# A change to a kernel

A Trainium2 kernel in raw Bass. Each change is traced through the code before it is run; then its result is given, and at the end why.

## The inputs

From the reference program:

~~~python
kernel_name = 'mk_perceiver_d2_seqx_r4_c86b9d'
~~~

The reference program's inputs, by name, type and shape:

~~~text
x: float32 [32, 64, 256]
ctx_768: float32 [32, 256, 192]
mask_BxS2_bk0: bool [32, 256]
L0_xattn_W_q: float32 [256, 512]
L0_xattn_W_k: float32 [192, 512]
L0_xattn_W_v: float32 [192, 512]
L0_xattn_W_o: float32 [512, 256]
L0_xattn_b_o: float32 [256]
L0_attn_wq: float32 [256, 256]
L0_attn_wk_a: float32 [64, 256]
L0_attn_wk_b: float32 [256, 64]
L0_attn_wv_a: float32 [64, 256]
L0_attn_wv_b: float32 [256, 64]
L0_attn_wo: float32 [256, 256]
L0_ffn_weight: float32 [256, 256]
L0_ffn_ln_gamma: float32 [256]
L0_ffn_ln_beta: float32 [256]
L1_xattn_Wq: float32 [256, 256]
L1_xattn_bq: float32 [256]
L1_xattn_Wk: float32 [256, 192]
L1_xattn_bk: float32 [256]
L1_xattn_Wv: float32 [256, 192]
L1_xattn_bv: float32 [256]
L1_xattn_Wo: float32 [256, 256]
L1_xattn_bo: float32 [256]
L1_attn_ln_scale: float32 [256]
L1_attn_ln_bias: float32 [256]
L1_attn_W_hidden: float32 [256, 1024]
L1_attn_b_hidden: float32 [1024]
L1_attn_W_qk: float32 [256, 128]
L1_attn_b_qk: float32 [128]
L1_attn_os_weight: float32 [2, 128]
L1_attn_os_bias: float32 [2, 128]
L1_attn_W_out: float32 [512, 256]
L1_attn_b_out: float32 [256]
L1_ffn_router_w: float32 [160, 256]
L1_ffn_expert_bias: float32 [160]
L1_ffn_w_gate: float32 [160, 128, 256]
L1_ffn_w_down: float32 [160, 256, 128]
L1_ffn_w_gate_shared: float32 [128, 256]
L1_ffn_w_down_shared: float32 [256, 128]
~~~

## The kernel

This version passes the check below. Parts that the changes do not touch are left out, as marked.

~~~python
from contextlib import ExitStack
from math import sqrt
import numpy as np
import concourse.bass as bass
from concourse import mybir
F32 = mybir.dt.float32
I32 = mybir.dt.int32
U32 = mybir.dt.uint32
U8 = mybir.dt.uint8
ALU = mybir.AluOpType
ACT = mybir.ActivationFunctionType
AX = mybir.AxisListType
P = 128
BATCHES, SEQ, DIM = 32, 64, 256
CTX, CDIM = 256, 192
TILES = BATCHES * SEQ // P
H0, D0 = 8, 64
H1, D1 = 16, 16
TOKENS = BATCHES * SEQ
EXPERTS, TOPK, INTER = 160, 8, 128
PAGE = 64
SLOTS = 32
DEEP = SLOTS // 8
PAIRS = TOKENS * TOPK
TURNS = -(-((PAIRS + EXPERTS * (PAGE - 1)) // PAGE) // SLOTS)
PAGES = SLOTS * TURNS
BLOCKS = PAGES // 2
DOUBLES = BLOCKS // 2
UNITS = DOUBLES // 2
AT_SP = 2
ROWS = PAGES * PAGE
CHUNKS = -(-PAGES // P)
PAGE_BITS = 9
NEAR = 4
WIDE = 272
NEG = -3.4028234663852886e38
PERIOD1, PERIOD2 = 26.0, 59.06
ORDER1 = {
    "keys": (-120.86, -12.67, -5.84, 0.77, 1.21),
    "rotate": (1.42, 1.43, 2.09, 2.31),
    "queries": (-28.31, -25.67, -24.35, -14.65, -13.55, -8.04, -6.94, -1.43),
    "keys_out": (0.55, 0.99, 4.74, 5.62),
    "attend": (8.92, 9.81),
    "unit0": (10.25, 10.69, 21.48, 23.47),
    "unit1": (11.79, 15.53, 18.84, 19.50),
    "unit2": (13.55, 16.64, 25.23, 27.87),
    "unit3": (13.77, 18.62, 22.14, 22.36),
    "gather": (21.92, 30.30, 35.58, 37.57, 38.67, 39.99, 40.43, 42.42),
    "latent": (43.30, 43.52, 46.38, 47.26, 47.70, 48.81, 49.91, 50.13, 50.35, 50.79, 51.67),
    "half0": (54.53, 55.42, 56.52, 57.18, 58.28, 58.94, 61.36),
    "clearing": (84.50, 107.19, 129.01, 149.72, 172.86, 196.87, 220.23, 242.04, 267.16, 289.64, 311.89, 332.60, 355.74, 379.31, 402.89, 424.70),
    "half1": (54.97, 57.84, 58.06, 58.72, 59.38, 60.48, 62.03),
    "project": (59.60, 59.82, 62.47, 62.91, 65.11, 66.21, 66.65, 67.09, 67.97, 69.08),
    "prepare": (68.19, 70.18, 70.40, 73.04, 75.03, 75.25),
    "keys_values": (357.94, 431.75, 436.82, 438.58, 441.45, 442.10, 442.11, 446.96, 461.28, 505.13),
    "contexts": (-117.99, 28.75, 30.08),
    "contexts_out": (29.86, 31.40, 34.26),
}
ORDER2 = {
    "keys_values": (-42.97, 143.67, 151.25, 161.85, 162.60, 166.38, 166.39, 173.20, 177.37, 180.02),
    "stage_c": (114.52, 117.55, 127.77, 129.67, 132.32, 132.70, 137.62, 139.13, 139.89, 142.92, 147.84),
    "scores0": (180.40,),
    "softmax2": (181.53, 186.46, 213.71, 216.36),
    "softmax1": (180.78, 184.94, 191.00, 197.81),
    "softmax0": (179.26, 184.56, 204.63, 209.93),
    "softmax3": (182.29, 193.65, 201.22, 208.41),
    "mix": (189.48, 212.96, 220.53, 223.94, 227.72, 229.61, 231.51, 231.89, 238.70),
    "softmax4": (196.30, 199.71, 218.26, 219.01),
    "scores1": (192.51,),
    "softmax5": (197.43, 205.38, 207.28, 212.20),
    "softmax7": (200.84, 209.55, 214.85, 224.69),
    "softmax6": (205.76, 217.12, 222.04, 228.10),
    "stage_e": (236.81, 253.84, 259.14, 262.55, 270.12, 271.64, 274.29, 275.80, 276.56, 276.94, 278.45, 278.83, 279.21, 281.86, 282.62, 283.37, 284.13, 286.40, 287.92, 288.30, 290.19, 292.84, 293.97, 295.11, 303.44),
    "stage_f": (300.79, 301.55, 302.30, 304.20, 305.71, 307.23, 311.01, 316.69, 320.48, 322.37, 332.59, 339.41, 343.95, 346.60, 352.28, 376.51, 377.64, 388.62, 391.27, 410.58),
    "count_pages": (333.73,),
    "common_in": (963.70, 1108.32, 1171.92, 1185.18, 1357.43, 1441.86, 1506.98, 1604.65),
    "order_pages": (1289.67, 1305.95, 1428.23, 1450.95, 1555.44, 1588.75),
    "common_turn": (1123.84, 1140.50, 1153.75, 1198.05, 1293.83, 1305.19, 1328.28, 1356.68),
    "common_up": (1135.58, 1151.48, 1276.42, 1326.01, 1338.13, 1352.13, 1481.23, 1489.18),
    "common_down": (1189.72, 1215.84, 1371.44, 1418.39, 1491.45, 1532.34, 1620.55, 1625.48),
    "common_out": (1199.18, 1316.55, 1327.15, 1449.43, 1463.44, 1477.83, 1636.08, 1782.97),
}
class Chain:
    def __init__(self, nc, ctx, eng, name):
        self.eng, self.sem, self.n = eng, ctx.enter_context(nc.semaphore(name)), 0
    def link(self, ins):
        self.n += 1
        ins.then_inc(self.sem, 1)
        self.eng.wait_ge(self.sem, self.n)
    def reset(self):
        if self.n:
            self.eng.sem_clear(self.sem)
        self.n = 0
def constants():
    ident = np.eye(P, dtype=np.float32)
    inv = 1.0 / 10000.0 ** (np.arange(0, D1, 2, dtype=np.float32) / D1)
    ang = np.arange(H1, dtype=np.float32)[:, None] * inv[None, :].astype(np.float32)
    rope = np.stack([np.cos(ang), np.sin(ang)]).astype(np.float32).reshape(1, 2 * P)
    return {
        "c_ident": ident, "c_head": (np.arange(P)[:, None] // D1 % 2 == np.arange(2)[None, :]).astype(np.float32), "c_rope": rope,
        "c_half": (np.arange(P)[:, None] // 64 == np.arange(2)[None, :]).astype(np.float32).repeat(D1, axis=1),
        "c_tri": np.triu(np.ones((P, P), np.float32), 1),
        "c_ones": np.ones((P, P), np.float32),
        "c_page": np.arange(CHUNKS * P, dtype=np.float32).reshape(CHUNKS, P).T,
        "c_pages": np.arange(PAGES, dtype=np.float32)[None, :],
        "c_owner": np.where(np.arange(EXPERTS) < EXPERTS - 1, 1.0, 1.0 - EXPERTS).astype(np.float32)[None, :],
        "c_pairs": ((np.arange(TILES)[None, :, None] * P + np.arange(P)[:, None, None]) * TOPK
                    + np.arange(TOPK)[None, None, :]).astype(np.uint32).reshape(P, TILES * TOPK),
    }
def bc(ap, axis, n):
    shape = list(ap.shape)
    shape[axis] = n
    return ap.broadcast_to(shape)
def phase2_weights(a, sb):
    loads = []
    def const(dst, src):
        loads.append((dst, src))
    def weights(name, rows, cols, p=P):
        w = sb(name, [p, rows // p, cols])
        const(w[:, :, :], a[name].rearrange("(c p) n -> p c n", p=p))
        return w
    def spread(name, n):
        w = sb(name, [P, n])
        const(w[:, :], bc(a[name].rearrange("(a n) -> a n", a=1), 0, P))
        return w
    def column(name, n):
        w = sb(name, [P, n])
        const(w[:, :], a[name])
        return w
    wf = weights("wf", DIM, DIM)
# ... lines 131 to 154 left out
    def __init__(self, nc, sem, name, plan):
        self.name, self.plan = name, plan
        self.sem = {e: sem(f"{name}_{e}") for e in ("pe", "dve", "act", "pool")}
        self.per, self.at = plan.get(name, ({e: 0 for e in self.sem}, {}))
        self.n, self.seen = {}, {}
    def done(self, i, e, ins, event):
        n = self.n.setdefault(i, {k: 0 for k in self.sem})
        n[e] += 1
        assert self.at.get(event, (e, n[e])) == (e, n[e]) and not any(v[e] for k, v in self.n.items() if k > i), (self.name, event, i)
        self.seen[event] = (e, n[e])
        self.plan[self.name] = (n, self.seen)
        ins.then_inc(self.sem[e], 1)
    def wait(self, eng, events, i):
        if i >= 0:
            e, k = max(self.at.get(event, ("pe", 1)) for event in ([events] if isinstance(events, str) else events))
            eng.wait_ge(self.sem[e], i * self.per[e] + k)
def weave(parts, order):
    due = []
    for start, name, part in parts:
        next(part)
        due.append([start + order[name][0], len(due), start, part, 0, order[name]])
    while due:
        due.sort()
        first = due[0]
        if next(first[3], due) is due:
            due.remove(first)
        else:
            first[4] += 1
            first[0] = max(first[0], first[2] + first[5][first[4]])
def later_keys(nc, a, G, D, bank, cT, kT, vv, weights, s_ctx):
    pe, act, sp = nc.tensor, nc.scalar, nc.sync
    wka, wkb, wva, wvb, bkd = weights
    def keys_values(i, banks_free=None):
# ... lines 188 to 225 left out
def phase2(nc, a, turns, keys_values, routes, rings, sem, bank, X, XN, ident, small, dchain, pool_waits, resident, kT, vv, qs, qb, bg2, sc):
    tops, rates, spots, table, xs_d, xf_d = routes
    ex, pT, xw, slot_id, w, xgT, (hidden, h), s_rows, s_table, s_w = rings
    pe, dve, act, pool, sp = nc.tensor, nc.vector, nc.scalar, nc.gpsimd, nc.sync
    ph = ExitStack()
    with ph:
        def sb(name, shape, dt=F32):
            return ph.enter_context(nc.sbuf_tensor(name, shape, dt))
        def pair(name, shape, dt=F32):
            return [sb(f"{name}{z}", shape, dt) for z in range(2)]
# ... lines 236 to 250 left out
        both = sb("bothC", [P, 512])
# ... lines 252 to 270 left out
        before = pair("before", [P, EXPERTS])
# ... lines 272 to 288 left out
        pool.memset(origin[:, :], 1.0).then_inc(s_set, 1)
        pool.memset(counts[:, :, :], 0.0).then_inc(s_set, 1)
        pool.memset(ends[1][:, :], 0.0).then_inc(s_set, 1)
        for z in range(2):
            pool.memset(xw[z][:, :, DIM:WIDE], 0.0).then_inc(s_set, 1)
        last_row = pool.to_reg(ROWS - 1)
        pe.transpose(bank[6][0:1, 0:P], sc[:, 7:8], ident[:, :]).then_inc(s_max, 1)
        dve.memset(ones_e[:, :], 1.0).then_inc(s_set, 1)
        dve.memset(lift[:, :], -1.0).then_inc(s_set, 1)
        dve.wait_ge(s_max, 1)
        dve.tensor_reduce(sc[0:1, 3:4], bank[6][0:1, 0:P], AX.X, ALU.max).then_inc(s_max, 1)
        pe.wait_ge(s_max, 2)
        pe.matmul(bank[7][:, 0:1], ones[0:1, 0, :], sc[0:1, 3:4], start=True, stop=True).then_inc(s_max, 1)
        dve.wait_ge(s_max, 3)
        link(dve.tensor_copy(sc[:, 2:3], bank[7][:, 0:1]))
        link(dve.reciprocal(sc[:, 3:4], sc[:, 2:3]))
        dve.tensor_scalar(sc[:, 5:6], sc[:, 2:3], float(np.float32(128.0 - 1e-5)) / 128, None, ALU.mult)
        link(dve.tensor_scalar(sc[:, 3:4], sc[:, 3:4], 128.0, None, ALU.mult))
        dve.tensor_scalar(sc[:, 4:5], sc[:, 2:3], sc[:, 1:2], 1.0 / 128, ALU.mult, ALU.mult)
        link(dve.tensor_scalar(sc[:, 6:7], sc[:, 5:6], -1.0, None, ALU.mult))
        dve.tensor_tensor(sc[:, 4:5], sc[:, 4:5], sc[:, 3:4], ALU.mult).then_inc(s_set, 1)
        for e in (pe, dve, pool):
            e.wait_ge(s_set, 11)
        dchain.reset()
        C, D, E, F, R, G = turns
        V, W, Y = (Count(nc, sem, n) for n in ("common_turn", "common_up", "common_down"))
        def halves(b):
            return b[:, 0:2 * P].rearrange("p (c n) -> p c n", c=2)
        def mean_var(S, i, st, x, name, scale=1.0, shift=1e-5):
            link(dve.bn_stats(st[:, 0:6], x))
            link(dve.bn_aggr(st[:, 6:8], st[:, 0:6]))
            S.done(i, "dve", dve.tensor_scalar(st[:, 8:9], st[:, 7:8], scale, shift, ALU.mult, ALU.add), name)
        def power(st):
            return pool.tensor_tensor(st[:, 9:10], st[:, 8:9], small[:, 0:1], ALU.pow)
        def stage_c(i):
            z = i % 2
            yield
            C.wait(pe, "qx", i - 1)
            D.wait(pe, "norm", i - 2)
            for c in range(2):
                last = pe.transpose(bank[4][:, c * P:(c + 1) * P], XN[:, i, c * P:(c + 1) * P], ident[:, :])
            C.done(i, "pe", last, "xqT")
            yield
            C.wait(dve, "xqT", i)
            C.wait(dve, "yc", i - 1)
            C.done(i, "dve", dve.tensor_scalar(xqT[:, :, :], halves(bank[4]), sc[:, 5:6], sc[:, 6:7], ALU.min, ALU.max), "xqTe")
            yield
            C.wait(pe, "xqTe", i)
            for c in range(2):
                last = pe.matmul(bank[4][:, DIM:512], xqT[:, c, :], tern[:, c, :], start=(c == 0), stop=(c == 1))
            C.done(i, "pe", last, "yc")
            yield
            C.wait(dve, "yc", i)
            C.wait(dve, "xb", i - 1)
            C.done(i, "dve", dve.scalar_tensor_tensor(out=x3[:, :], in0=bank[4][:, DIM:512], scalar=sc[:, 4:5], in1=X[:, i, :],
                                                      op0=ALU.mult, op1=ALU.add), "x3")
            C.wait(dve, "x3", i)
            mean_var(C, i, stC, x3[:, :], "var")
            yield
            C.wait(pool, "var", i)
            C.done(i, "pool", power(stC), "rstd")
            yield
            C.wait(dve, "rstd", i)
            C.wait(dve, "xnT", i - 1)
            C.done(i, "dve", dve.tensor_scalar(xnC[:, :], x3[:, :], stC[:, 6:7], stC[:, 9:10], ALU.subtract, ALU.mult), "xn")
            yield
            E.wait(pool, "x4", i - 2)
            C.wait(pool, "x3", i)
            C.done(i, "pool", pool.tensor_tensor(xbC[z][:, :], x3[:, :], bod[:, :], ALU.add), "xb")
            yield
            C.wait(pe, "xn", i)
            for c in range(2):
                last = pe.transpose(bank[4][:, c * P:(c + 1) * P], xnC[:, c * P:(c + 1) * P], ident[:, :])
            C.done(i, "pe", last, "xnT")
            yield
            C.wait(act, "xnT", i)
            C.wait(act, "q", i - 1)
            C.done(i, "act", act.copy(xT[:, :, :], halves(bank[4])), "xT")
            yield
            C.wait(pe, "xT", i)
            C.wait(pe, "x3", i)
            for m in range(2):
                for c in range(2):
                    last = pe.matmul(bank[4][:, DIM + m * P:DIM + (m + 1) * P], wqd[:, c, m * P:(m + 1) * P], xT[:, c, :],
                                     start=(c == 0), stop=(c == 1))
            C.done(i, "pe", last, "q")
            yield
            C.wait(act, "q", i)
            D.wait(act, "s1", i - 2)
            for m in range(2):
                src = bank[4][:, DIM + m * P:DIM + (m + 1) * P].rearrange("p (b t) -> p b t", b=2)
                for h in range(2):
                    last = act.activation(qx[z][:, m, :, h, :], src, ACT.Identity, bias=qb[:, m, h:h + 1], scale=qs[:, h:h + 1])
            C.done(i, "act", last, "qx")
        def scores(i, m):
            z = i % 2
            yield
            if m == 0:
                C.wait(pe, "qx", i)
                for name in ("k0e", "k1e", "v0e", "v1e"):
                    G.wait(pe, name, i)
            for b in range(2):
                for hp in range(4):
                    if m and b == 0:
                        D.wait(pe, f"e{hp}", i)
                    rows = slice(32 * hp, 32 * hp + 32)
                    last = pe.matmul(bank[hp][:, 256 * b:256 * b + 256], qx[z][rows, m, b, :, :].rearrange("p h t -> p (h t)"),
                                     kT[z][rows, m, 256 * b:256 * b + 256], start=True, stop=True)
            D.done(i, "pe", last, f"s{m}")
        def softmax(i, u):
            m, hp, bk = u // 4, u % 4, bank[4 + u % 2]
            yield
            D.wait(dve, f"s{m}", i)
            D.wait(dve, f"e{u}", i - 1)
            D.done(i, "dve", dve.tensor_reduce(nm[:, u, :], bank[hp][:, :].rearrange("p (b n) -> p b n", b=2), AX.X, ALU.max, negate=True), f"m{u}")
            yield
            D.wait(act, f"m{u}", i)
            D.wait(act, f"pT{u}", i - 1)
# ... lines 407 to 420 left out
            for q in range(4):
                last = pe.transpose(bk[:, q * P:(q + 1) * P], ex[:, u, q * P:(q + 1) * P], ident[:, :])
            D.done(i, "pe", last, f"pT{u}")
            yield
# ... lines 425 to 428 left out
        def mix(i):
# ... lines 430 to 446 left out
            for m in range(2):
                for b in range(2):
                    last = pe.transpose(bank[5][:, (2 * m + b) * P:(2 * m + b + 1) * P], recx[:, m, b, :], ident[:, :])
            D.done(i, "pe", last, "recT")
            yield
# ... lines 452 to 483 left out
        def stage_e(j):
# ... lines 485 to 511 left out
            for c in range(2):
                last = pe.transpose(bank[6][:, c * P:(c + 1) * P], xnE[:, 1, c * P:(c + 1) * P], ident[:, :])
            E.done(j, "pe", last, "xnT")
            yield
# ... lines 516 to 622 left out
        def grow(j):
            R.wait(pool, "spot", j)
            R.wait(pool, "ids", j - 1)
            pool.tensor_scalar(grown[:, 0, :], need[:, :], float(PAGE), None, ALU.mult)
            step(pool.tensor_tensor(grown[:, 1, :], more[:, :], fresh[:, 1, :], ALU.mult))
            pool.tensor_tensor(room[:, :], room[:, :], grown[:, 0, :], ALU.add)
            pool.tensor_tensor(lift[:, :], lift[:, :], grown[:, 0, :], ALU.add)
            R.done(j, "pool", pool.tensor_tensor(origin[:, :], origin[:, :], grown[:, 1, :], ALU.add), "grown")
        def stage_f(j):
# ... lines 632 to 635 left out
            for c in range(2):
                last = pe.transpose(bank[7][:, c * P:(c + 1) * P], xw[z][:, 0, c * P:(c + 1) * P], ident[:, :])
            F.done(j, "pe", last, "xfT")
            yield
# ... lines 640 to 709 left out
        def count_pages(j):
            yield
            few, many = P * TOPK * j // PAGE, (P * TOPK * (j + 1) + EXPERTS * (PAGE - 1)) // PAGE
            unsure = [c for c in range(CHUNKS) if P * (c + 1) > few and P * c < many]
            for n, c in enumerate(unsure):
                last = dve.scalar_tensor_tensor(out=(late[:, :], spot[:, 0, :])[n % 2], in0=ends[j % 2][:, 1:], scalar=page[:, c:c + 1],
                                                in1=owner[:, :] if j < TILES - 1 else ones_e[:, :], op0=ALU.is_le, op1=ALU.mult, accum_out=counts[:, c, j:j + 1])
                if n % 2 and c < unsure[-1]:
                    link(last)
            R.done(j, "dve", last, "counted")
            R.wait(dve, "counted", j)
        def order_pages():
# ... lines 722 to 734 left out
            for c in range(CHUNKS):
                last = pe.matmul(bank[7][:, c * P:(c + 1) * P], bc(keys[:, 0, c:c + 1], 1, P), ident[:, :], start=True, stop=True)
            last.then_inc(s_pages, 1)
            yield
# ... lines 739 to 769 left out
        def common_in():
            for n in range(TILES // 2):
                yield
                if n == 0:
                    D.wait(sp, [f"pT{u}" for u in range(8)], TILES - 1)
                V.wait(sp, "pe", n - 3)
                for z in range(2):
                    sp.wait_ge(s_xf[z], (n + 1) * 16)
                sp.dma_start(ex[:, 5 + n % 3, :].rearrange("p (g n) -> p g n", g=2), xf_d.rearrange("(q g p) n -> q p g n", g=2, p=P)[n]).then_inc(s_common[n % 3], 16)
        def common_turn():
            for n in range(TILES // 2):
# ... lines 781 to 785 left out
                for z in range(2):
                    for c in range(2):
                        last = pe.transpose(bank[n % 2][:, c * DIM + z * P:c * DIM + (z + 1) * P], ex[:, 5 + n % 3, z * DIM + c * P:z * DIM + (c + 1) * P], ident[:, :])
                V.done("pe", last)
                V.wait(act, "pe", n)
                W.wait(act, "pe", n - 2)
                V.done("act", act.copy(ex[:, n % 2, :], bank[n % 2][:, :]))
        def common_up():
            for n in range(TILES // 2):
                yield
                V.wait(pe, "act", n)
                W.wait(pe, "act", n - 2)
                for c in range(2):
                    last = pe.matmul(bank[2 + n % 2][:, 0:DIM], wgs[:, c, :], ex[:, n % 2, c * DIM:(c + 1) * DIM], start=(c == 0), stop=(c == 1))
                W.done("pe", last)
                W.wait(act, "pe", n)
                Y.wait(act, "pe", n - 2)
                W.done("act", act.activation(ex[:, 4, n % 2 * DIM:n % 2 * DIM + DIM], bank[2 + n % 2][:, 0:DIM], ACT.Silu))
        def common_down():
            for n in range(TILES // 2):
                yield
                if n == 0:
                    D.wait(pe, "norm", TILES - 1)
                    E.wait(pe, ("x4", "x5"), TILES - 1)
                W.wait(pe, "act", n)
                Y.wait(pe, "dve", n - 3)
                for z in range(2):
                    at = n % 2 * DIM + z * P
                    last = pe.matmul(bank[4 + n % 3][:, z * DIM:(z + 1) * DIM], ex[:, 4, at:at + P], wds[:, 0, :], start=True, stop=True)
                Y.done("pe", last)
        def common_out():
            for n in range(TILES // 2):
                yield
                Y.wait(dve, "pe", n)
                Y.done("dve", dve.tensor_tensor(X[:, 2 * n:2 * n + 2, :], bank[4 + n % 3][:, :].rearrange("p (g n) -> p g n", g=2), X[:, 2 * n:2 * n + 2, :], ALU.add))
# ... lines 821 to 833 left out
    def __init__(self, nc, sem, name):
        self.sem = {e: sem(f"{name}_{e}") for e in ("pe", "dve", "act")}
    def done(self, e, ins):
        ins.then_inc(self.sem[e], 1)
    def wait(self, eng, e, b):
        if b >= 0:
            eng.wait_ge(self.sem[e], b + 1)
def load_numbers(nc, engine, words, m, n):
    return nc.values_load_multi_w_load_instructions(words[0:1, 8 * m:8 * m + n], engines=[engine])[1]
def load_weights(nc, a, which, m, w, s_w):
    for k in range(8):
        nc.sync.dma_start(w[m % DEEP * 8 + k], a["wexp"][bass.ds(which[k], 1)].rearrange("a p n -> (a p) n"),
                          bounds_check="skip_entire_dma").then_inc(s_w[m % DEEP], 16)
def experts(nc, a, sem, bank, ident, table, xs_d, y_d, X, tops, rates, spots, wts, spare, rings, dchain, out):
    pe, dve, act, pool, sp = nc.tensor, nc.vector, nc.scalar, nc.gpsimd, nc.sync
    FLIP, DOWN, AHEAD, WEIGHED, EARLY = 1, 2, 4, 12, 3
    FETCHED, RESULTS, HELD = 16, 6, 2
    ex, pT, xw, slot_id, w, xgT, (hidden, h), s_rows, s_table, s_w = rings
    ph = ExitStack()
    with ph:
        xg = ph.enter_context(nc.sbuf_tensor("xg", [P, FETCHED, 2, WIDE], F32))
        y = ph.enter_context(nc.sbuf_tensor("y", [P, RESULTS, 2, DIM], F32))
        zw = ph.enter_context(nc.sbuf_tensor("zw", [P, TILES, TOPK], F32))
        total = ph.enter_context(nc.sbuf_tensor("total", [P, 4, TILES], F32))
        junk = ph.enter_context(nc.sbuf_tensor("junk", [P, 2, EXPERTS], F32))
# ... lines 859 to 864 left out
        T, U, V, D = (Count(nc, sem, n) for n in ("turn", "up", "flip", "down"))
# ... lines 866 to 868 left out
        def room_for(queue, m):
            for gone in range(2 * m - FETCHED, 2 * m + 2 - FETCHED):
                if gone >= 0:
                    queue.wait_ge(s_y[gone % RESULTS], (gone // RESULTS + 1) * 32)
                    T.wait(queue, "pe", gone)
        def fetch(queue, m, g, half, page):
            queue.dma_start(xg[half * PAGE:(half + 1) * PAGE, (2 * m + g // 2) % FETCHED, g % 2, :], pages[bass.ds(page, 1)].rearrange("a p n -> (a p) n"),
                            bounds_check="skip_entire_dma").then_inc(s_g[m % (FETCHED // 2)], 16)
        def at_sp(m):
            return 4 if m < EARLY else AT_SP
        def rows_sp(m):
            page = load_numbers(nc, mybir.EngineType.SP, table[1], m, 4)
            room_for(sp, m)
            for k in range(at_sp(m)):
                fetch(sp, m, k // 2, k % 2, page[k])
        def load(m):
            which = load_numbers(nc, mybir.EngineType.SP, table[0], m, 8)
            D.wait(sp, "pe", 2 * (m - DEEP) + 1)
            load_weights(nc, a, which, m, w, s_w)
        def rows_act(m):
            page = load_numbers(nc, mybir.EngineType.Activation, table[1], m, 8)
            room_for(act, m)
            for k in range(at_sp(m), 8):
                fetch(act, m, k // 2, k % 2, page[k])
        def turn(m):
            pe.wait_ge(s_g[m % (FETCHED // 2)], (m // (FETCHED // 2) + 1) * 128)
            for d in (2 * m, 2 * m + 1):
                bk = bank[d % 2]
                T.wait(pe, "dve", d - 2)
                for c in range(2):
                    for g in range(2):
                        last = pe.transpose(bk[:, (2 * c + g) * P:(2 * c + g + 1) * P], xg[:, d % FETCHED, g, c * P:(c + 1) * P], ident[:, :])
                T.done("pe", last)
                T.wait(dve, "pe", d)
                U.wait(dve, "pe", m - HELD)
                T.done("dve", dve.tensor_copy(xgT[d % 4], bk[:, :]))
# ... lines 905 to 919 left out
        def flip(m):
            bk = bank[4 + m % 2]
            U.wait(pe, "act", m)
            V.wait(pe, "dve", m - 2)
            for g in range(4):
                last = pe.transpose(bk[:, g * P:(g + 1) * P], hidden[m % HELD][:, g * P:(g + 1) * P], ident[:, :])
            V.done("pe", last)
            V.wait(dve, "pe", m)
            D.wait(dve, "pe", 2 * (m - HELD) + 1)
            V.done("dve", dve.tensor_copy(h[m % HELD], bk[:, :]))
        def down(m):
            V.wait(pe, "dve", m)
            for d in (2 * m, 2 * m + 1):
                bk, n = bank[6 + d % 2], d % RESULTS
                D.wait(pe, "dve", d - 2)
                for g in range(2):
                    for half in range(2):
                        at = (2 * (d % 2) + g) * P + half * PAGE
                        last = pe.matmul(bk[half * PAGE:(half + 1) * PAGE, g * DIM:(g + 1) * DIM], h[m % HELD][:, at:at + PAGE],
                                         w[m % DEEP * 8 + 4 * (d % 2) + 2 * g + half][:, DIM:2 * DIM], start=True, stop=True)
                D.done("pe", last)
                D.wait(dve, "pe", d)
                if d >= RESULTS:
                    dve.wait_ge(s_y[n], d // RESULTS * 32)
                D.done("dve", dve.tensor_copy(y[:, n, :, :].rearrange("p g n -> p (g n)"), bk[:, :]))
                D.wait(pool, "dve", d)
                for g in range(2):
                    who = xg[:, d % FETCHED, g, DIM:DIM + 1].bitcast(U32)
                    pool.indirect_dma_start(out=y_d, out_offset=bass.IndirectOffsetOnAxis(ap=who, axis=0), in_=y[:, n, g, :],
                                            in_offset=None, bounds_check=last_pair, oob_is_err=False).then_inc(s_y[n], 16)
        def weigh(b):
            t, k = divmod(b, WEIGHED)
            if t >= TILES:
                return
            if k == 0:
                link(dve.tensor_scalar(rates[:, t, :], rates[:, t, :], -3.0e38, None, ALU.max))
            if k < TOPK:
                last = dve.scalar_tensor_tensor(out=junk[:, k % 2, :], in0=spots[:, t, :], scalar=tops[:, t, k:k + 1], in1=rates[:, t, :],
                                                op0=ALU.is_equal, op1=ALU.mult, accum_out=zw[:, t, k:k + 1])
                if k % 2:
                    link(last)
                if (t, k) == (TILES - 1, TOPK - 1):
                    link(dve.reciprocal(zw[:, :, :], zw[:, :, :]))
                    link(dve.tensor_reduce(total[:, 0, :], zw[:, :, :], AX.X, ALU.add))
                    link(dve.tensor_scalar(total[:, 1, :], total[:, 0, :], -1.0, 1e-9, ALU.mult, ALU.add))
                    link(dve.reciprocal(total[:, 2, :], total[:, 1, :]))
                    link(dve.tensor_scalar(total[:, 3, :], total[:, 2, :], -2.5, None, ALU.mult))
                    dve.tensor_tensor(wts[:, :, :], zw[:, :, :], bc(total[:, 3, :].rearrange("p (t o) -> p t o", o=1), 2, TOPK),
                                      ALU.mult).then_inc(s_wts, 1)
        def spread(n):
            if n == 0:
                act.wait_ge(s_wts, 1)
                D.wait(act, "pe", DOUBLES - 1)
            t, k = diags[n // TOPK], n % TOPK
            act.activation(diag[n], ident[:, :], ACT.Copy, scale=wts[:, t, k:k + 1]).then_inc(s_diag, 1)
        for z in range(2):
            sp.wait_ge(s_rows[z], 16 * TOPK * TILES // 2)
            act.wait_ge(s_rows[z], 16 * TOPK * TILES // 2)
        for m in range(EARLY):
            rows_act(m)
        rows_sp(0)
        for m in range(UNITS):
            load(m)
            if m + 1 < UNITS:
                rows_sp(m + 1)
        for m in range(UNITS + DOWN):
            if m < UNITS:
                turn(m)
            if DOWN <= m:
                down(m - DOWN)
            if FLIP <= m < UNITS + FLIP:
                flip(m - FLIP)
            if m < UNITS:
                up(m)
                for n in range(min(2 * m + EARLY, m + AHEAD), min(2 * m + 2 + EARLY, m + 1 + AHEAD, UNITS)):
                    rows_act(n)
                for b in range(4 * m, 4 * m + 4):
                    weigh(b)
        g = [xg[:, 4 * z:4 * z + 4, :, :].rearrange("p d g n -> p (d g n)")[:, 0:TOPK * DIM] for z in range(4)]
        g += [buf[:, 4 * z:4 * z + 4, :].rearrange("p u n -> p (u n)") for buf in (ex, pT) for z in range(2)]
        RING = len(g)
        g = [v.rearrange("p (k n) -> p k n", k=TOPK) for v in g]
        s_row, used = s_w, [TURNS * 128] * DEEP + [0] * (RING - DEEP)
        s_sum = [sem(f"s_sum{z}") for z in range(2)]
        s_mix, s_copy, s_late, s_joined = sem("s_mix"), sem("s_copy"), sem("s_late_rows"), sem("s_joined")
        mine = y_d.rearrange("(t p k) n -> t p k n", t=TILES, p=P)
        outs = out.rearrange("(t p) n -> t p n", p=P)
        place = {t: sums[:t].count(sums[t]) for t in range(TILES)}
        for queue in (sp, act):
            for n in range(RESULTS):
                queue.wait_ge(s_y[n], 32 * ((DOUBLES - n - 1) // RESULTS + 1))
        for t in range(TILES):
            gone = t - RING
            if gone >= 0:
                if sums[gone] == "p":
                    sp.wait_ge(s_mix, place[gone] + 1)
                else:
                    sp.wait_ge(s_sum[place[gone] % 2], (place[gone] // 2 + 1) * TOPK)
            queue = act if t < RING and t % 2 else sp
            if t < TILES - 1:
                queue.dma_start(g[t % RING], mine[t]).then_inc(s_row[t % RING], 16)
            else:
                queue.dma_start(g[t % RING][:, 0:TOPK // 2, :], mine[t][:, 0:TOPK // 2, :]).then_inc(s_row[t % RING], 16)
                queue.dma_start(g[t % RING][:, TOPK // 2:TOPK, :], mine[t][:, TOPK // 2:TOPK, :]).then_inc(s_late, 16)
        for n in range(len(diag)):
            spread(n)
        for t in diags:
            n, bk = place[t], bank[place[t] % 4]
            pe.wait_ge(s_diag, (n + 1) * TOPK)
            if n >= 4:
                pe.wait_ge(s_copy, n - 3)
            pe.matmul(bk[:, 0:DIM], ident[:, :], X[:, t, :], start=True, stop=False)
            pe.wait_ge(s_row[t % RING], used[t % RING] + (t // RING + 1) * 16)
            mine_k = TOPK // 2 if t == TILES - 1 else TOPK
            for k in range(mine_k):
                last = pe.matmul(bk[:, 0:DIM], diag[n * TOPK + k], g[t % RING][:, k, :], start=False, stop=(k == mine_k - 1))
# ... lines 1036 to 1077 left out
    def load(group, name, shape, dst, src):
        buf = sb(name, shape)
        groups[group].append((dst(buf), src))
        return buf
# ... lines 1082 to 1104 left out
def phase1(nc, a, plan, keys_values, sem, bank, X, XN, ident, head, small, dchain, resident, loads, prepared, sc, amaxes, xs_d):
    pe, dve, act, pool, sp = nc.tensor, nc.vector, nc.scalar, nc.gpsimd, nc.sync
    ph = ExitStack()
    with ph:
        def sb(name, shape, dt=F32):
            return ph.enter_context(nc.sbuf_tensor(name, shape, dt))
        def pair(name, shape, dt=F32):
            return [sb(f"{name}{z}", shape, dt) for z in range(2)]
# ... lines 1113 to 1115 left out
        qs, qb, bg2, both = prepared
# ... lines 1117 to 1133 left out
        oT = sb("oTA", [P, 4, P])
        x1 = pair("x1", [P, DIM])
        stB = sb("stB", [P, 16])
        xnB = sb("xnB", [P, DIM])
# ... lines 1138 to 1158 left out
        def fetch(queue, group):
            for dst, src in groups[group]:
                queue.dma_start(dst, src).then_inc(s_group[group], 16)
        def fetched(eng, group):
            eng.wait_ge(s_group[group], 16 * len(groups[group]))
        act.dma_start(X[:, 0, :], xs[:, 0, :]).then_inc(s_first, 16)
        act.dma_start(ident[:, :], a["c_ident"]).then_inc(s_id, 16)
        fetch(act, "q")
        groups["o"].append((head[:, :], a["c_head"]))
# ... lines 1168 to 1174 left out
        K, Q, A, N, B = (Turns(nc, sem, n, plan) for n in ("K", "Q", "A", "N", "B"))
        def mean_var(S, i, st, x, name, scale=1.0, shift=1e-5):
            link(dve.bn_stats(st[:, 0:6], x))
            link(dve.bn_aggr(st[:, 6:8], st[:, 0:6]))
            S.done(i, "dve", dve.tensor_scalar(st[:, 8:9], st[:, 7:8], scale, shift, ALU.mult, ALU.add), name)
        def power(st):
            return pool.tensor_tensor(st[:, 9:10], st[:, 8:9], small[:, 0:1], ALU.pow)
# ... lines 1182 to 1212 left out
        def keys_out(i):
            z = i % 2
            for m in range(4):
                yield
                K.wait(act, f"k{m}", i)
                A.wait(act, "s1", i - 2)
                K.done(i, "act", act.copy(kT[z][:, m, :], bank[m][:, :]), f"k{m}e")
# ... lines 1220 to 1250 left out
        def contexts_out(i):
            for q in range(3):
                yield
                eng, en, copy = ((act, "act", act.copy), (dve, "dve", dve.tensor_copy))[q % 2]
                N.wait(eng, ("c0", "c1", "cx")[q], i)
                N.wait(eng, "o", i - 1)
                N.done(i, en, copy(cx[:, q, :], bank[q][:, :]), f"c{q}e")
        def queries(i):
# ... lines 1259 to 1283 left out
            for c in range(2):
                last = pe.transpose(bank[4][:, c * P:(c + 1) * P], xnA[:, c * P:(c + 1) * P], ident[:, :])
            Q.done(i, "pe", last, "xnT")
            yield
# ... lines 1288 to 1303 left out
            if i == 0:
                fetched(pool, "m")
            N.wait(pool, "x1", i - 2)
            Q.done(i, "pool", pool.tensor_tensor(xb[z][:, :], X[:, i, :], bo[:, :], ALU.add), "xb")
        def unit(i, j):
# ... lines 1309 to 1334 left out
            elif j == 1:
                N.wait(pe, "x1", i - 1)
            else:
                A.wait(pe, f"pT{j - 2}e", i)
            for n in range(2):
                for c in range(2):
                    at = (2 * n + c) * P
                    last = pe.transpose(bank[4 + j % 2][:, at:at + P], sm[:, j, n, c * P:(c + 1) * P], ident[:, :])
            A.done(i, "pe", last, f"pT{j}")
            yield
# ... lines 1345 to 1365 left out
        def gather(i):
# ... lines 1367 to 1405 left out
            for m in range(4):
                last = pe.transpose(bank[5][:, m * P:(m + 1) * P], oA[:, m * P:(m + 1) * P], ident[:, :])
            N.done(i, "pe", last, "oT")
            yield
# ... lines 1410 to 1421 left out
            Q.wait(dve, "xb", i)
            N.done(i, "dve", dve.tensor_tensor(x1[z][:, :], bank[5][:, 0:DIM], xb[z][:, :], ALU.add), "x1")
        def latent(i):
            z = i % 2
            yield
            N.wait(dve, "x1", i)
            mean_var(B, i, stB, x1[z][:, :], "var")
            yield
            B.wait(pool, "var", i)
# ... lines 1431 to 1433 left out
            B.wait(dve, "xnT", i - 1)
            B.done(i, "dve", dve.tensor_scalar(xnB[:, :], x1[z][:, :], stB[:, 6:7], stB[:, 9:10], ALU.subtract, ALU.mult), "xn")
            yield
            B.wait(pe, "xn", i)
            B.wait(pe, "ot", i - 1)
            for c in range(2):
                last = pe.transpose(bank[6][:, c * P:(c + 1) * P], xnB[:, c * P:(c + 1) * P], ident[:, :])
            B.done(i, "pe", last, "xnT")
            yield
# ... lines 1443 to 1493 left out
        def half(i, f):
# ... lines 1495 to 1498 left out
                if c == 1:
                    B.wait(pe, "kx", i)
                for m in range(2):
                    for b in range(2):
                        at = 256 * f + P * m
                        last = pe.matmul(bank[6 + c % 2][64 * b:64 * b + 64, at:at + P], qTB[rows, m, 64 * b:64 * b + 64],
                                         kx[rows, m, b, :, :].rearrange("p h n -> p (h n)"), start=True, stop=True)
                B.done(i, "pe", last, f"s{c}")
            for c in (2 * f, 2 * f + 1):
                yield
                src = bank[6 + c % 2][:, 256 * f:256 * f + 256].rearrange("p (h n) -> p h n", h=4)
                B.wait(dve, f"s{c}", i)
                link(dve.tensor_reduce(negm[:, c, :], src, AX.X, ALU.max, negate=True))
                B.wait(dve, f"pT{f}", i - 1)
                B.done(i, "dve", dve.tensor_tensor(pB[:, c, :].rearrange("p (h n) -> p h n", h=4), src,
                                                   bc(negm[:, c, :].rearrange("p (h o) -> p h o", o=1), 2, 64), ALU.add), f"d{c}")
            yield
            B.wait(act, f"d{2 * f + 1}", i)
            blk = pB[:, 2 * f:2 * f + 2, :].rearrange("p c n -> p (c n)")
            B.done(i, "act", act.activation(blk, blk, ACT.Exp, scale=0.25), f"e{f}")
            yield
            B.wait(dve, f"e{f}", i)
            B.done(i, "dve", dve.tensor_reduce(sumB[:, 2 * f:2 * f + 2, :].rearrange("p c h -> p (c h)"),
                                               pB[:, 2 * f:2 * f + 2, :].rearrange("p c (h n) -> p (c h) n", h=4), AX.X, ALU.add), f"sum{f}")
            yield
            B.wait(pe, f"e{f}", i)
            B.wait(pe, f"d{f + 2}", i)
            for n in range(4):
                c, m = 2 * f + n // 2, n % 2
                last = pe.transpose(bank[6 + f][:, n * P:(n + 1) * P], pB[:, c, m * P:(m + 1) * P], ident[:, :])
            B.done(i, "pe", last, f"pT{f}")
            yield
            B.wait(act, f"pT{f}", i)
            B.wait(act, "pv", i - 1)
            B.done(i, "act", act.copy(pTB[:, 4 * f:4 * f + 4, :], bank[6 + f][:, :].rearrange("p (n q) -> p n q", n=4)), f"pT{f}e")
        def project(i):
            z = i % 2
            yield
            B.wait(dve, ("sum0", "sum1"), i)
            B.done(i, "dve", dve.reciprocal(recB[:, :, :], sumB[:, :, :]), "rec")
            yield
            B.wait(pool, "rec", i)
            B.wait(pool, "recT", i - 1)
            for m in range(2):
                last = pool.tensor_copy(recx[:, m, :, :, :], bc(recB[:, :, 2 * m:2 * m + 2].rearrange("p c (h o) -> p c h o", o=1), 3, D1))
            B.done(i, "pool", last, "recx")
            yield
            B.wait(pe, "pT0e", i)
            B.wait(pe, "pT1e", i)
            for m in range(2):
                for b in range(2):
                    for c in range(4):
                        u, n = 4 * m + c, 4 * (c // 2) + 2 * (c % 2) + m
                        last = pe.matmul(bank[6][32 * c:32 * c + 32, P * m + 64 * b:P * m + 64 * b + 64], vx[:, b, u, :],
                                         pTB[:, n, 64 * b:64 * b + 64], start=True, stop=True)
            B.done(i, "pe", last, "pv")
            B.wait(pe, "recx", i)
            for m in range(2):
                last = pe.transpose(bank[7][:, m * P:(m + 1) * P], recx[:, m, :, :, :].rearrange("p c h d -> p (c h d)"), ident[:, :])
            B.done(i, "pe", last, "recT")
            yield
            B.wait(act, "recT", i)
            B.wait(act, "ot", i - 1)
            B.done(i, "act", act.copy(recT[:, :], bank[7][:, 0:DIM]), "recTe")
            yield
            B.wait(dve, "pv", i)
            B.wait(dve, "recTe", i)
            B.wait(dve, "yp", i - 1)
            B.done(i, "dve", dve.tensor_tensor(oTB[:, :, :].rearrange("p m n -> p (m n)"), bank[6][:, 0:DIM], recT[:, :], ALU.mult), "ot")
            yield
            B.wait(pe, "ot", i)
            B.wait(pe, "recTe", i)
            for c in range(2):
                last = pe.matmul(bank[7][:, 0:DIM], oTB[:, c, :], wos[:, c, :], start=(c == 0), stop=(c == 1))
            B.done(i, "pe", last, "yp")
            yield
            B.wait(dve, "yp", i)
            B.done(i, "dve", dve.tensor_tensor(X[:, i, :], bank[7][:, 0:DIM], x1[z][:, :], ALU.add), "x2")
            B.wait(dve, "x2", i)
            mean_var(B, i, stB, X[:, i, :], "var3", 1.0 + 1e-3, 1e-8)
            yield
            B.wait(pool, "var3", i)
            B.done(i, "pool", power(stB), "rstd3")
            yield
            link(dve.scalar_tensor_tensor(out=t3[:, 0, :], in0=X[:, i, :], scalar=stB[:, 6:7], in1=gam[:, :], op0=ALU.subtract, op1=ALU.mult))
            yield
            B.wait(dve, "rstd3", i)
            link(dve.scalar_tensor_tensor(out=XN[:, i, :], in0=t3[:, 0, :], scalar=stB[:, 9:10], in1=bet[:, :], op0=ALU.mult, op1=ALU.add))
            B.done(i, "dve", dve.tensor_reduce(amaxes[:, i:i + 1], XN[:, i, :], AX.X, ALU.max, apply_absolute_value=True), "xn3")
        def clearing():
            for i in range(TILES):
                yield
                if i == 0:
                    act.wait_ge(s_setup, 5)
                act.dma_start(spaces[i], bc(zeros[:, :].rearrange("p (q m) -> p q m", q=1), 1, ROWS // TOKENS)).then_inc(s_clear, 16)
        def rotate():
            yield
            cos, sin = rope[:, 0:P], rope[:, P:2 * P]
            for n, (dst, src, np_) in enumerate(((wqs[:, 0, :], wraw[:, 0, :], P), (wqs[:, 1, :], wraw[:, 1, :], P), (wlb[0:64, :], wraw[0:64, 2, :], 64))):
                yield
                if n == 0:
                    fetched(dve, "o")
                s4 = src.rearrange("p (n t) -> p t n", t=2)
                d4 = dst.rearrange("p (n t) -> p t n", t=2)
                tmp, tmp2 = t3[0:np_, 0, 0:P], t3[0:np_, 0, P:2 * P]
                dve.tensor_tensor(tmp, s4[:, 1, :], sin[0:np_], ALU.mult)
                link(dve.tensor_tensor(tmp2, s4[:, 0, :], cos[0:np_], ALU.mult))
                dve.tensor_tensor(d4[:, 0, :], tmp2, tmp, ALU.subtract)
                tmp, tmp2 = t3[0:np_, 1, 0:P], t3[0:np_, 1, P:2 * P]
                dve.tensor_tensor(tmp, s4[:, 0, :], sin[0:np_], ALU.mult)
                link(dve.tensor_tensor(tmp2, s4[:, 1, :], cos[0:np_], ALU.mult))
                link(dve.tensor_tensor(d4[:, 1, :], tmp2, tmp, ALU.add))
            dve.memset(idle[:, 1:2], 0.0).then_inc(s_rot, 1)
        def prepare():
            yield
            for e in (dve, pe):
                e.wait_ge(s_load, 16 * len(loads))
            dve.tensor_reduce(sc[:, 0:1], wf[:, :, :], AX.XY, ALU.add, apply_absolute_value=True).then_inc(s_prep, 1)
            dve.tensor_scalar(bqd[:, :], bqd[:, :], 0.25, None, ALU.mult).then_inc(s_prep, 1)
            dve.tensor_scalar(bqk[:, :], bqk[:, :], 0.5, None, ALU.mult)
            dve.tensor_scalar(qs[:, :], head[:, :], 0.25, None, ALU.mult)
            dve.tensor_scalar(bg2[:, :], bg[:, :], 0.5, None, ALU.mult)
            for c in range(2):
                last = dve.tensor_scalar(both[:, c, :], cones[:, 0, :], bvd[:, c:c + 1], None, ALU.mult)
            last.then_inc(s_prep, 1)
            yield
            B.wait(pe, "x2", 0)
            pe.wait_ge(s_prep, 3)
            pe.matmul(bank[7][:, 256:257], cones[:, 0, :], sc[:, 0:1], start=True, stop=True)
            for c in range(2):
                last = pe.matmul(bank[7][:, 0:DIM], both[:, c, :], wod[:, c, :], start=(c == 0), stop=(c == 1))
            last.then_inc(s_prep, 1)
            yield
            dve.wait_ge(s_prep, 4)
            link(dve.tensor_scalar(sc[:, 1:2], bank[7][:, 256:257], 1.0 / (DIM * DIM), None, ALU.mult))
            dve.tensor_tensor(bod[:, :], bank[7][:, 0:DIM], bod[:, :], ALU.add).then_inc(s_prep, 1)
            yield
            link(dve.tensor_scalar(sc[:, 5:6], sc[:, 1:2], 1e-5, None, ALU.add))
            link(dve.reciprocal(sc[:, 6:7], sc[:, 5:6]))
            for m in range(2):
                dve.tensor_scalar(qb[:, m, :], head[:, :], bqd[:, m:m + 1], None, ALU.mult)
            yield
            link(dve.tensor_scalar(wtmp[:, :, :], wf[:, :, :], sc[:, 6:7], None, ALU.mult))
            link(dve.tensor_scalar(tern[:, :, :], wtmp[:, :, :], 0.5, None, ALU.is_gt))
            yield
            link(dve.tensor_scalar(wtmp[:, :, :], wtmp[:, :, :], -0.5, None, ALU.is_lt))
            link(dve.tensor_tensor(tern[:, :, :], tern[:, :, :], wtmp[:, :, :], ALU.subtract))
        def banks_free():
            A.wait(pe, "t3", TILES - 1)
            for q in range(3):
                N.wait(pe, f"c{q}e", TILES - 1)
        parts = [(0.0, "keys_values", keys_values(0, banks_free))] + [(0.0, p.__name__, p()) for p in (clearing, rotate, prepare)]
        for i in range(TILES):
            at = i * PERIOD1
            parts += [(at, p.__name__, p(i)) for p in (keys, keys_out, contexts, contexts_out, queries, attend, gather, latent, project)]
            parts += [(at, f"unit{j}", unit(i, j)) for j in range(4)] + [(at, f"half{f}", half(i, f)) for f in range(2)]
        weave(parts, ORDER1)
        B.wait(dve, "xn3", TILES - 1)
        dve.tensor_reduce(sc[:, 7:8], amaxes[:, :], AX.X, ALU.max).then_inc(s_prep, 1)
        pe.wait_ge(s_prep, 6)
        sp.wait_ge(s_clear, 16 * TILES)
        dchain.reset()
    nc.all_engine_barrier()
def program(nc, a, out, plan):
    ctx = ExitStack()
    with ctx:
        dve, pool = nc.vector, nc.gpsimd
        def sb(name, shape, dt=F32):
            return ctx.enter_context(nc.sbuf_tensor(name, shape, dt))
        bank = [ctx.enter_context(nc.psum_tensor(f"bank{k}", [P, 512], F32)) for k in range(8)]
        def sem(name):
            return ctx.enter_context(nc.semaphore(name))
        X = sb("X", [P, TILES, DIM])
        XN = sb("XN", [P, TILES, DIM])
        amaxes = sb("amaxes", [P, TILES])
        ident = sb("ident", [P, P])
        head = sb("head", [P, 2])
        small = sb("small", [P, 16])
        dchain = Chain(nc, ctx, dve, "dve_chain")
        pool_waits = Chain(nc, ctx, pool, "pool_waits")
        wts = sb("wts", [P, TILES, TOPK])
        xs_d = nc.dram_tensor("xs_d", (ROWS, WIDE), F32, kind="Internal").ap()
        xf_d = nc.dram_tensor("xf_d", (TOKENS, DIM), F32, kind="Internal").ap()
        y_d = nc.dram_tensor("y_d", (PAIRS, DIM), F32, kind="Internal").ap()
        resident, loads = phase2_weights(a, sb)
        sc = sb("sc", [P, 8])
        prepared = (sb("qs", [P, 2]), sb("qb", [P, 2, 2]), sb("bg2", [P, 4]), sb("both", [P, 2, P]))
        turns = [Turns(nc, sem, n, plan) for n in "CDEFRG"]
        cT, kT, vv = [sb("cT20", [P, 2, 512])], [sb("kTC0", [P, 2, 512])], [sb("vvC0", [P, 4, DIM])]
        keys_values = later_keys(nc, a, turns[5], turns[1], bank, cT, kT, vv, resident[4:8] + resident[9:10], [sem(f"s_ctx2{z}") for z in range(2)])
        phase1(nc, a, plan, keys_values, sem, bank, X, XN, ident, head, small, dchain, resident, loads, prepared, sc, amaxes, xs_d)
        cT.append(sb("cT21", [P, 2, 512]))
        kT.append(sb("kTC1", [P, 2, 512]))
        vv.append(sb("vvC1", [P, 4, DIM]))
        tern, bh = resident[0], resident[15]
        tops, spots = sb("tops", [P, TILES, TOPK]), sb("spots", [P, TILES, EXPERTS])
        rates = XN[:, :, 0:EXPERTS]
        ex, pT = sb("ex", [P, 8, 512]), sb("pTC", [P, 8, 512])
        xw = [sb(f"xw{z}", [P, TOPK, WIDE]) for z in range(2)]
        slot_id = [sb(f"slot_id{z}", [P, TOPK], U32) for z in range(2)]
        table = [buf.bitcast(I32)[0:1, 0:PAGES] for buf in (xw[0][:, :, :].rearrange("p k n -> p (k n)")[:, 512 * 3:], tern[:, :, :].rearrange("p c n -> p (c n)"))]
        wf, wh, wout, wqd, wod = resident[1], resident[14], resident[21], resident[2], resident[3]
        flat = lambda buf: buf.rearrange("p m n -> p (m n)")
        spare = [flat(buf) for buf in (cT[0][:, :, :], cT[1][:, :, :], kT[0][:, :, :], kT[1][:, :, :], vv[0][:, :, :], vv[1][:, :, :])]
        w = [pT[:, z, :] for z in range(8)] + [wh[:, z // 2, z % 2 * 512:z % 2 * 512 + 512] for z in range(4)]
        w += [flat(wout[:, 2 * z:2 * z + 2, :]) for z in range(2)] + [flat(buf[:, :, :]) for buf in (wqd, wod, wf)]
        w += [buf[:, 512 * z:512 * z + 512] for buf in spare for z in range(2)]
# ... lines 1706 to 1708 left out
        rings = (ex, pT, xw, slot_id, w, xgT, (hidden, h), [sem(f"s_rows_stored{z}") for z in range(2)], sem("s_table"), [sem(f"s_w{z}") for z in range(8)])
        phase2(nc, a, turns, keys_values, (tops, rates, spots, table, xs_d, xf_d), rings, sem, bank, X, XN, ident, small, dchain, pool_waits, resident,
               kT, vv, *prepared[0:3], sc)
        experts(nc, a, sem, bank, ident, table, xs_d, y_d, X, tops, rates, spots, wts, spare, rings, dchain, out)
def lay_out(i):
    c = np.ascontiguousarray
# ... lines 1715 to 1749 left out
def kernel(**inputs):
    import concourse.bacc as bacc
    from concourse.bass_utils import run_bass_kernel_spmd
    arrays = lay_out(inputs)
    plan = {}
    for _ in range(2):
        nc = bacc.Bacc("TRN2", target_bir_lowering=False, num_devices=1)
        a = {n: nc.dram_tensor(f"in_{n}", v.shape, mybir.dt.from_np(v.dtype), kind="ExternalInput").ap() for n, v in arrays.items()}
        out = nc.dram_tensor("out", (TOKENS, DIM), F32, kind="ExternalOutput").ap()
        program(nc, a, out, plan)
    r = run_bass_kernel_spmd(nc, [{f"in_{n}": v for n, v in arrays.items()}], core_ids=[0])
    return r.results[0]["out"].reshape(BATCHES, SEQ, DIM)
~~~

## The check

Each version is built for the chip and then run in the instruction-level simulator with its race detector on. The run must end, and the outputs must be finite and agree with the reference within bounds. A version can fail by a data race, a semaphore race, a deadlock, NaN or inf, wrong values, a read of memory that it has not written, or a refusal by the build. The simulator fills memory that was never written with NaN and refuses most reads of bytes that still belong to an earlier tile. The race detector takes semaphore waits and drains, with what follows from them, as order. Queue order serves between TensorE's matmuls and transposes, except in the row-tile case below; on another engine it does not order a compute instruction's write after an earlier compute instruction's read, whatever the distance. It also counts as data races, when nothing orders them, two engines on one PSUM bank and 32-partition quadrant, reads included; two matmuls from different row tiles of one tiling mode into one bank and quadrant; and two Pool instructions in which different Q7 cores both read or both write the same 16 partitions, the cores being counted from each operand's start partition. A wait on an engine's compute instruction covers its earlier compute instructions. Most reads of SBUF or PSUM bytes last written under another tensor's name are refused, padding included.

## Change 1, to the kernel above

~~~diff
--- before.py
+++ after.py
@@ -80,6 +80,9 @@
     "common_down": (1189.72, 1215.84, 1371.44, 1418.39, 1491.45, 1532.34, 1620.55, 1625.48),
     "common_out": (1199.18, 1316.55, 1327.15, 1449.43, 1463.44, 1477.83, 1636.08, 1782.97),
 }
+def keep_busy(nc, where, ident, n):
+    for _ in range(n):
+        nc.tensor.transpose(where[:, 0:P], ident[:, :], ident[:, :])
 class Chain:
     def __init__(self, nc, ctx, eng, name):
         self.eng, self.sem, self.n = eng, ctx.enter_context(nc.semaphore(name)), 0
@@ -333,6 +336,8 @@
             C.wait(dve, "yc", i - 1)
             C.done(i, "dve", dve.tensor_scalar(xqT[:, :, :], halves(bank[4]), sc[:, 5:6], sc[:, 6:7], ALU.min, ALU.max), "xqTe")
             yield
+            if i < 2:
+                keep_busy(nc, bank[5], ident, 6)
             C.wait(pe, "xqTe", i)
             for c in range(2):
                 last = pe.matmul(bank[4][:, DIM:512], xqT[:, c, :], tern[:, c, :], start=(c == 0), stop=(c == 1))
@@ -356,6 +361,8 @@
             C.wait(pool, "x3", i)
             C.done(i, "pool", pool.tensor_tensor(xbC[z][:, :], x3[:, :], bod[:, :], ALU.add), "xb")
             yield
+            if i < 2:
+                keep_busy(nc, bank[5], ident, 20)
             C.wait(pe, "xn", i)
             for c in range(2):
                 last = pe.transpose(bank[4][:, c * P:(c + 1) * P], xnC[:, c * P:(c + 1) * P], ident[:, :])
@@ -982,9 +989,12 @@
             load(m)
             if m + 1 < UNITS:
                 rows_sp(m + 1)
+        keep_busy(nc, bank[7], ident, 50)
         for m in range(UNITS + DOWN):
             if m < UNITS:
                 turn(m)
+            if m == 0:
+                keep_busy(nc, bank[7], ident, 30)
             if DOWN <= m:
                 down(m - DOWN)
             if FLIP <= m < UNITS + FLIP:
@@ -1543,6 +1553,9 @@
                 last = pool.tensor_copy(recx[:, m, :, :, :], bc(recB[:, :, 2 * m:2 * m + 2].rearrange("p c (h o) -> p c h o", o=1), 3, D1))
             B.done(i, "pool", last, "recx")
             yield
+            if i == TILES - 1:
+                N.wait(pe, "x1", i)
+                keep_busy(nc, bank[5], ident, 6)
             B.wait(pe, "pT0e", i)
             B.wait(pe, "pT1e", i)
             for m in range(2):
@@ -1566,6 +1579,8 @@
             B.wait(dve, "yp", i - 1)
             B.done(i, "dve", dve.tensor_tensor(oTB[:, :, :].rearrange("p m n -> p (m n)"), bank[6][:, 0:DIM], recT[:, :], ALU.mult), "ot")
             yield
+            if i == TILES - 1:
+                keep_busy(nc, bank[5], ident, 7)
             B.wait(pe, "ot", i)
             B.wait(pe, "recTe", i)
             for c in range(2):
@@ -1655,6 +1670,7 @@
         weave(parts, ORDER1)
         B.wait(dve, "xn3", TILES - 1)
         dve.tensor_reduce(sc[:, 7:8], amaxes[:, :], AX.X, ALU.max).then_inc(s_prep, 1)
+        keep_busy(nc, bank[5], ident, 24)
         pe.wait_ge(s_prep, 6)
         sp.wait_ge(s_clear, 16 * TILES)
         dchain.reset()
~~~

### Trace

1. The hunks, in order.
- New helper `keep_busy`: n PE transposes of `ident` into `where[:, 0:P]`, with no wait and no increment.
- `stage_c`, before the `xqTe` wait, i = 0 and 1: 6 transposes into bank 5.
- `stage_c`, before the `xn` wait, i = 0 and 1: 20 transposes into bank 5.
- `experts`, before the unit loop: 50 into bank 7. After `turn(0)`: 30 into bank 7.
- `project`, i = 15, before `pv`: a wait on N `x1`, then 6 into bank 5. Before `yp`: 7 into bank 5.
- `phase1`, after the weave: 24 into bank 5 before `pe.wait_ge(s_prep, 6)`.

2. Helper legality. Output is [128,128] F32 in PSUM, input and identity are `ident` [128,128] F32 in SBUF, and the engine is TensorE. All 128 rows are used, so no row tiling differs. `ident` was loaded by `act.dma_start(ident...)` and had been read by PE transposes before every call site. Legal. No increment is added, so the `Turns` counts and the assertion in `done` are untouched. Each transpose overwrites columns 0 to 127 of its bank with the identity, so the bank must hold nothing live there and no other engine may be at it.

3. `project`, i = 15. Is bank 5 free? Its printed phase-1 users are `unit` (`bank[4 + j % 2]`, odd j) and `gather` (`bank[5]` for oT, then the read `bank[5][:, 0:DIM]` that makes x1). The last tile's x1 is the last printed read of it, and `N.wait(pe, "x1", i)` stands in front. Could the wait block on something issued behind it on PE? `gather`'s last slot is 42.42 and `project`'s third is 62.47 with the same start, so x1 and its producers are already issued. It closes at that wait. The 7 before `yp` and the 24 after the weave come later on PE and inherit the order. The woven `keys_values(0, ...)` has its bank lines left out; `banks_free` waits for t3 and the c0e to c2e copies, and c0e to c2e are reads of banks 0 to 2, so nothing printed puts it on bank 5.

4. The 24 before `s_prep`. The DVE reduce reads `amaxes` and writes `sc`, neither of which the 24 fillers touch. Closed; the barrier follows.

5. `stage_c`, i = 0. Phase 2 weaves by `ORDER2`; the call that adds its parts is left out, but both phases share `weave` and `PERIOD2 = 59.06` is the tile spacing the tables were drawn for. The segments of `stage_c` are xqT 114.52, xqTe 117.55, yc 127.77, x3 129.67, rstd 132.32, xn 132.70, xb 137.62, xnT 139.13, xT 139.89, q 142.92, qx 147.84: eleven, matching the eleven yields. So the 6 go out at 127.77 and the 20 at 139.13. Bank 5's printed phase-2 users before the common part are odd `softmax` units (`bank[4 + u % 2]`) and `mix` (recT). The first of these, `softmax1` of tile 0, begins at 180.78. Bank 5 is idle after the phase-1 barrier. Closed for i = 0.

6. `stage_c`, i = 1, first call: 127.77 + 59.06 = 186.83. `softmax1` of tile 0 has four slots: max 180.78 (DVE), exp 184.94 (ACT), transposes 191.00 (PE, bank 5), and 197.81 for the segment after the transposes. At 186.83 nothing live has been put in bank 5 yet; the transposes at 191.00 are later on PE and overwrite all four quarters of the bank. TensorE writes land in issue order, as the Trainium skill's page on PSUM states for matmuls. Closed.

7. `stage_c`, i = 1, second call: 139.13 + 59.06 = 198.19. Is bank 5 live there? On PE at 191.00, `softmax1` of tile 0 issued
`pe.transpose(bk[:, q * P:(q + 1) * P], ex[:, u, q * P:(q + 1) * P], ident[:, :])` for q = 0..3, with bk = `bank[5]`, then `D.done(i, "pe", last, "pT1")`. The segment at 197.81 is lines 425 to 428, left out. PSUM data has to be taken out of the bank by ACT or DVE, since PE cannot read it and Pool and DMA cannot reach it; the result buffer `pT` exists for that. So the evacuation of bank 5 is handed to ACT or DVE at 197.81, and the next PE work put at 198.19 is 20 writes to `bank[5][:, 0:128]`.

8. Is there a PE wait between 191.00 and 198.19 that covers that evacuation? The PE entries in between: `scores1` of tile 0 at 192.51, whose waits are `D.wait(pe, f"e{hp}", i)` for hp = 0..3. The latest of these, e3, is the exponential of `softmax3` at 193.65, issued before 197.81, so it does not cover a read issued after it on ACT, nor one issued at 197.81 on DVE. `softmax4` at 196.30 is its DVE maximum. `softmax0` transposes at 204.63 and `softmax3` transposes at 201.22 come later. `mix` at 189.48 is its first segment, partly left out, and precedes the transposes. `keys_values` of tile 1 has slots 16.09, then 202.73 onward; that of tile 0 is woven in phase 1. `stage_e` of tile 0 starts at 236.81. `stage_c` of tile 1 at 186.83 waited for xqTe, issued at 176.61.

9. The waits within the new segment itself: the diff puts `keep_busy(nc, bank[5], ident, 20)` ahead of `C.wait(pe, "xn", i)`. That wait is for a DVE instruction at 191.76, which is before 197.81 in any case, so even it would not cover the evacuation. Nothing on PE orders the 20 transposes after the read of pT1. The PE may reach them as soon as `scores1` is issued, while the reader still waits for, or is inside, its read of bank 5.

10. Consequence. PE writes bank 5 in all four quadrants while ACT or DVE reads it: an unordered write after read, and a PSUM bank conflict, which the Trainium skill's page on PSUM says the hardware does not arbitrate. If PE gets there first, the first quarter of the unit's transposed probabilities becomes the identity, so values could be wrong too; the race is reported whichever finishes first.

11. `experts`, bank 7. Bank 7 was read in phase 2 through `stage_f` and `order_pages`. The 30 after `turn(0)` stand behind `pe.wait_ge(s_g[...])`, whose DMAs use the table that phase 2 computed. The 50 precede that wait. In the former code the first PE writes to bank 7 in `down(0)` followed `V.wait(pe, "dve", m)`; here they do not. The last printed PE wait on DVE is `Y.wait(pe, "dve", n - 3)` at n = 7, which covers DVE work up to common_out 4 at 1463.44. `order_pages` has segments at 1555.44 and 1588.75, and lines 739 to 769 and 821 to 833 are left out. Not decided; a possible second fault of the same kind. Against the expert pipeline, `down` writes bank 7 on PE later in order and no DVE read of it occurs before that.

12. Weighing. The phase-1 calls close at the x1 wait, and i = 0 closes by the idle bank. For i = 1, the second burst falls 0.38 after the issue of the reader of `softmax1` with no wait covering it, on every schedule that follows the printed order. The bank 7 burst is only possible. The forecast is a data race on PSUM bank 5 between the filler transposes of `stage_c(1)` and the evacuation of `pT1` of tile 0.

Verdict before the run: it fails with a data race (chance of passing: 10 in 100).

### Result

The version failed with a data race.

~~~text
PsumBankConflict: PSUM bank conflict (core 0): PE WRITE(bank5) and the earlier Activation READ(bank5) both use PSUM bank 5, partitions 0-31, and nothing orders them: the earlier instruction is Activation instruction #485 and engine PE is only synchronized with Activation instructions through #484.
Prior Instruction I-7242 : ACT TensorCopy wait:S[D_pe]>=2 out=[dt.float32@pTC_set+512:[[4096, 128], [1, 512]]] in=[dt.float32@bank5_set:[[512, 128], [1, 512]]]  update:S[D_act]++1
Current Instruction I-7243 :  PE Matmult out=[dt.float32@bank5_set:[[512, 128], [1, 128]]] in=[dt.float32@ident_set:[[128, 128], [1, 128]], dt.float32@ident_set:[[128, 128], [1, 128]]] start_tensor_calc=True stop_tensor_calc=True is_transpose=True tile_size=(128, 128) tile_position=(0, 0) 
  Fil
~~~

## Trying a fix

Steps 7 to 9 found this: I-7242, Activation #485, copies `bank5` into `pTC`; I-7243 is the first of the 20 fillers, with PE synchronized only through #484. The repair needs a bank whose last reader is covered: bank 4 after `x3`. Step 11's bank 7 bursts get likewise bank 3.

~~~diff
--- before.py
+++ after.py
@@ -363,5 +363,6 @@
             yield
             if i < 2:
-                keep_busy(nc, bank[5], ident, 20)
+                C.wait(pe, "x3", i)
+                keep_busy(nc, bank[4], ident, 20)
             C.wait(pe, "xn", i)
             for c in range(2):
@@ -990,10 +991,10 @@
             if m + 1 < UNITS:
                 rows_sp(m + 1)
-        keep_busy(nc, bank[7], ident, 50)
+        keep_busy(nc, bank[3], ident, 50)
         for m in range(UNITS + DOWN):
             if m < UNITS:
                 turn(m)
             if m == 0:
-                keep_busy(nc, bank[7], ident, 30)
+                keep_busy(nc, bank[3], ident, 30)
             if DOWN <= m:
                 down(m - DOWN)
~~~

In `stage_c`, `x3` is the last read of bank 4 before `xnT`, and even softmax units transpose later. The wait precedes `xn` and adds no increment or cycle. Bank 3 was last read in print by the Silu of `common_up`, which `W.wait(pe, "act", n)` at n = 7 covers. The remaining risk is a left-out reader of bank 3 in `order_pages`, or an unseen expert use; both look unlikely. Chance of passing: 87 in 100.

The patched version passed the check.

The pass confirms bank 4 behind `x3` as a cure of the race. The wait holds the 20 fillers back until `x3`, at i = 0 too, where bank 5 was idle, so part of the gap before `xn` goes unfilled. The move of the bank 7 bursts answers a doubt and no fault that a run found: step 11 left the 50 undecided and tied the 30 to `s_g`. No run tested that move alone, both banks were chosen with some of their possible users in left-out lines, and nothing ran on a chip.

## Why change 1 failed

Rule: two engines on one bank and quadrant need an order, by the check and the Trainium skill's PSUM page. That page has a TensorE write against a ScalarE read raise `PSUM_COLLISION` with mostly wrong data, so on a chip an overlap would raise that error and mostly spoil the data copied; this was not run. Before the change, PE put nothing into bank 5 in `stage_c`, so no wait for that copy was needed there.

The trace in hindsight. Steps 7 to 9 decided it, and they hold. Steps 7 and 10 left the reader as ACT or DVE because the evacuation lines are left out; the message names ACT. Step 6 closed the 6-transpose burst at 186.83, which the patched version keeps on bank 5 and which passed. Step 11's doubt about the 50 fillers on bank 7 stays open in print, since the patched version moved them. Step 5 rested partly on left-out key lines; the pass supports it for the 6 fillers of i = 0, since the 20 had left bank 5.

To carry over. When filler PE writes are put into a woven schedule, add the tile period to each segment's slot and check, for every tile they run in, that a PE wait covers the last ACT or DVE read of the target bank.
